# A change to a kernel

A Trainium2 kernel in Tile for eight cores. Each change is traced through the code before it is run; then its result is given, and at the end why.

## The inputs

From the reference program:

~~~python
kernel_name = 'mk_conv_preact_d2_conv_nhwc64_e7ce08'
_drawn_inputs = setup_float32
def setup_float32(seed: int = 0):
    np.random.seed(seed)
    _w = jnp.asarray
    def _rec_inputs():
        import jax
        import jax.numpy as jnp
        _gk = jax.random.key(0)
        x = -0.000125 + 0.9999 * jax.random.normal(jax.random.fold_in(_gk, 1), (8, 256, 256, 64), jnp.float32)
        return x
    x = _rec_inputs()
    def _L0_conv_setup():
        import jax, jax.numpy as jnp
        import numpy as np
        MODES = 12
        IN_C = 64
        OUT_C = 64
        key = jax.random.key(0)
        k1, k2, k3 = jax.random.split(key, 3)
        x = jax.random.normal(k1, (8, 256, 256, IN_C), dtype=jnp.float32)
        w_real = jax.random.normal(k2, (IN_C, OUT_C, MODES, MODES), dtype=jnp.float32) * 0.01
        w_imag = jax.random.normal(k3, (IN_C, OUT_C, MODES, MODES), dtype=jnp.float32) * 0.01
        return {'x': x, 'w_real': w_real, 'w_imag': w_imag}
    _L0_conv_all = _L0_conv_setup()
    _L0_conv_in = {k: v for k, v in _L0_conv_all.items() if k in ('w_real', 'w_imag', )}
    del _L0_conv_all
    def _L1_conv_setup():
        import jax, jax.numpy as jnp
        import numpy as np
        M0F, M0B, M1 = (16, 16, 17)
        key = jax.random.key(0)
        k1, k2, k3 = jax.random.split(key, 3)
        X = jax.random.normal(k1, (16, 128, 128, 64), dtype=jnp.float32)
        kernel_re = jax.random.uniform(k2, (32, 17, 64, 64), dtype=jnp.float32)
        kernel_im = jax.random.uniform(k3, (32, 17, 64, 64), dtype=jnp.float32)
        return {'X': X, 'kernel_re': kernel_re, 'kernel_im': kernel_im}
    _L1_conv_all = _L1_conv_setup()
    _L1_conv_in = {k: v for k, v in _L1_conv_all.items() if k in ('kernel_re', 'kernel_im', )}
    del _L1_conv_all
    return {
        "x": x,
        "L0_conv_w_real": _L0_conv_in["w_real"],
        "L0_conv_w_imag": _L0_conv_in["w_imag"],
        "L1_conv_kernel_re": _L1_conv_in["kernel_re"],
        "L1_conv_kernel_im": _L1_conv_in["kernel_im"],
    }
def setup_float32(seed=0):
    import zlib
    import numpy as np
    out = dict(_drawn_inputs(seed))
    spreads = {}
    factors = {'L0_conv_w_real': 4.281, 'L0_conv_w_imag': 4.268}
    for name, (base, spread) in spreads.items():
        noise = np.random.default_rng([zlib.crc32(name.encode()), seed]).standard_normal(out[name].shape)
        drawn = base * np.exp(spread * noise) if base else spread * noise
        out[name] = jnp.asarray(drawn.astype(out[name].dtype))
    for name, factor in factors.items():
        out[name] = (out[name] * factor).astype(out[name].dtype)
    return out
def setup_inputs():
    return {k: jnp.asarray(v).astype(jnp.bfloat16) for k, v in setup_float32(0).items()}
~~~

## The kernel

This version passes the check below.

~~~python
import ml_dtypes
import numpy as np
from concourse import bass, mybir
from concourse.libnrt import PhysicalAddress, get_dma_mask_from_physical, logical_to_physical_core_id
BF = mybir.dt.bfloat16
F32 = mybir.dt.float32
ALU = mybir.AluOpType
ACT = mybir.ActivationFunctionType
ET = mybir.EngineType
AX = mybir.AxisListType
N2 = 65536
GROUPS = [(0, 1), (2, 3, 4), (5, 6, 7)]
NG = len(GROUPS)
def input_shard_spec():
    return {"x": (None, None, ("core_a", "core_b", "hbm"), None)}
def _modes(s):
    if s == 0:
        return [0, 8, -16, -8], [("c", 0), ("s", 16), ("c", 8), ("s", 8), ("c", 16)]
    return [s, s + 8, -s, -(s + 8)], [("c", s), ("s", s), ("c", s + 8), ("s", s + 8), None]
def _hval(comp):
    h = np.arange(256)
    if comp is None:
        return np.zeros(256)
    t = 2 * np.pi * comp[1] * h / 256
    return np.cos(t) if comp[0] == "c" else np.sin(t)
def _offsets(cols):
    off, o = {}, 0
    for k, n in cols.items():
        off[k] = (o, o + n)
        o += n
    return off, o
_SIZES = sorted({len(g) for g in GROUPS})
_BF = {"hf": 80, "wfb": 136, "hi": 512, "idn": 128, "ones": 1}
_FF = {"pm": 64, "gm": 64, "f0": 1, "eps": 1}
for _n in _SIZES:
    _BF.update({f"cb{_n}": 32 * _n, f"wi{_n}": 32 * _n})
    _FF.update({f"selt{_n}": 2 * _n, f"cf{_n}": 24 * _n, f"cfz{_n}": 24 * _n, f"cz{_n}": 8 * _n,
                f"fd{_n}": 2 * _n, f"fx{_n}": 4 * _n, f"fz{_n}": 2 * _n, f"mask{_n}": 4 * _n})
def _tables():
    bo, bn = _offsets(_BF)
    fo, fn = _offsets(_FF)
    tb = np.zeros((8, 128, bn))
    tf = np.zeros((8, 128, fn), np.float32)
    hf = np.zeros((256, 8, 5))
    hi = np.zeros((8, 5, 256))
    for s in range(8):
        _, hc = _modes(s)
        for a in range(5):
            hf[:, s, a] = _hval(hc[a])
            hi[s, a] = _hval(hc[a])
    hf = hf.reshape(2, 128, 40).transpose(1, 0, 2).reshape(128, 80)
    hi = hi.reshape(40, 256)
    nn = np.arange(17)
    for s in range(8):
        ms, hc = _modes(s)
        def put(name, v):
            v = np.asarray(v).reshape(np.shape(v)[0], -1)
            tab, off = (tb, bo) if name in bo else (tf, fo)
            assert v.shape[1] == off[name][1] - off[name][0], name
            tab[s, : v.shape[0], off[name][0] : off[name][1]] = v
        w = 32 * s + np.arange(32)
        cs = np.stack([np.cos(2 * np.pi * np.outer(w, nn) / 256), np.sin(2 * np.pi * np.outer(w, nn) / 256)], -1)
        wfb = np.zeros((32, 4, 17, 2, 4))
        for c in range(4):
            wfb[:, c, :, :, c] = cs
        comb = np.zeros((2, 5, 4, 2))
        cf = np.zeros((4, 3, 2))
        for j, m in enumerate(ms):
            ac = hc.index(("c", abs(m)))
            sg = 1.0 if m >= 0 else -1.0
            comb[0, ac, j, 0] += 1
            comb[1, ac, j, 1] -= 1
            cf[j, 2 if ac == 4 else 0] = [1, -1]
            if m != 0:
                as_ = hc.index(("s", abs(m)))
                comb[0, as_, j, 1] -= sg
                comb[1, as_, j, 0] -= sg
                cf[j, 1] = [-sg, -sg]
        up_comb = np.stack([-comb[..., 1], comb[..., 0]], -1)
        lo, up = np.zeros((4, 2)), np.zeros((4, 2))
        for p in range(2):
            lo[p] = up[p] = 0.5
            lo[2 + p], up[2 + p] = [0.5, -0.5], [-0.5, 0.5]
        if s == 0:
            lo[0], up[0], lo[2], up[2] = [1, 0], [0, 1], 0, 0
        half = lambda a, b: np.concatenate([np.repeat(a.reshape(1, -1), 64, 0), np.repeat(b.reshape(1, -1), 64, 0)])
        f0 = 1.0 if s == 0 else 0.0
        g = np.kron(np.eye(32), np.ones((2, 2)))
        put("hf", hf)
        put("wfb", wfb.reshape(128, 136))
        hi2 = np.zeros((2, 40, 2, 256))
        for ch in range(2):
            hi2[ch, :, ch] = hi
        put("hi", hi2.reshape(80, 512))
        put("idn", np.eye(128))
        put("ones", np.ones((128, 1)))
        put("pm", np.concatenate([g, g]))
        put("gm", g)
        put("f0", np.full((128, 1), f0))
        put("eps", np.full((128, 1), 1e-5))
        for n in _SIZES:
            dup = lambda v: np.repeat(np.asarray(v, float)[..., None], n, -1)
            cb = np.zeros((n, 8, 5, 2, 2, 4, 2, n))
            wi = np.zeros((n, 17, 2, n, 32))
            for b in range(n):
                for hf_, c in enumerate((comb, up_comb)):
                    cb[b, :, :, hf_, :, :, :, b] = c.transpose(1, 0, 2, 3)[None]
                wi[b, :, :, b, :] = cs.transpose(1, 2, 0)
            put(f"cb{n}", cb.reshape(40 * n, 32 * n))
            put(f"wi{n}", wi.reshape(34 * n, 32 * n))
            put(f"selt{n}", np.tile(np.eye(2 * n), (8, 1)))
            put(f"cf{n}", half(dup(cf), dup(cf)) / 1.0)
            put(f"cfz{n}", half(dup(cf), dup(cf)) / N2)
            put(f"cz{n}", half(dup(lo), dup(up)) / 2)
            put(f"fd{n}", half(dup([f0, 0]), dup([0, f0])))
            put(f"fx{n}", -0.5 * half(dup([f0, 0, 0, f0]), dup([0, f0, -f0, 0])))
            put(f"fz{n}", half(dup([0.5 * f0 / N2, -0.5 * f0 / N2]), np.zeros(2 * n)))
            put(f"mask{n}", np.tile(dup([1.0, 1.0] + [1.0 if s < 4 else 0.0] * 2).reshape(1, -1), (128, 1)))
    return tb.astype(ml_dtypes.bfloat16), tf, bo, fo
def kernel(tc, ins, outs):
    nc = tc.nc
    x, out = ins["x"], outs[0]
    wre, wim = ins["L0_conv_w_real"], ins["L0_conv_w_imag"]
    kre, kim = ins["L1_conv_kernel_re"], ins["L1_conv_kernel_im"]
    tb_np, tf_np, bo, fo = _tables()
    tb_d = nc.inline_tensor(tb_np, name="tab_bf")
    tf_d = nc.inline_tensor(tf_np, name="tab_f")
    pid = nc.sync.partition_id()
    sync_dep = mybir.DependencyInfo(mybir.DependencyClass.Sync, mybir.DependencyReason.DATA)
    from contextlib import ExitStack
    with ExitStack() as es:
        P = lambda name, bufs=1, **kw: es.enter_context(tc.tile_pool(name=name, bufs=bufs, **kw))
        big = P("big")
        fw = P("fw", 2)
        fw1 = P("fw1")
        mx = P("mx", 2)
        ps = P("ps", 2, space=bass.MemoryType.PSUM)
        ps1 = P("ps1", 2, space=bass.MemoryType.PSUM)
        tb = big.tile([128, tb_np.shape[2]], BF, name="tb")
        tf = big.tile([128, tf_np.shape[2]], F32, name="tf")
        B = lambda k, p=128: tb[0:p, bo[k][0]:bo[k][1]]
        F = lambda k, p=128: tf[0:p, fo[k][0]:fo[k][1]]
        xt = [big.tile([128, 2, 2048], BF, name=f"xt{b}") for b in range(8)]
        slots = [big.tile([128, 2048], BF, name=f"slot{s}") for s in range(7)]
        cm = [big.tile([128, 2560], BF, name=f"cm{g}") for g in range(NG)]
        sr = [big.tile([16 * len(GROUPS[g]), 64], F32, name=f"sr{g}") for g in range(NG)]
        tr = [big.tile([16 * len(GROUPS[g]), 64], F32, name=f"tr{g}") for g in range(NG)]
        kt = big.tile([128, 4, 1152], BF, name="kt")
        ks = big.tile([128, 2, 2, 17, 64], BF, name="ks")
        w0r = big.tile([128, 2, 64, 12], BF, name="w0r")
        w0 = big.tile([128, 2, 12, 2, 64], BF, name="w0")
        cols = [big.tile([128, 2 * len(GROUPS[g])], F32, name=f"col{g}") for g in range(NG)]
        warm = big.tile([128, 1], F32, name="warm")
        issued = []
        def load(o, i, depth=3):
            d = nc.sync.dma_start(out=o, in_=i)
            if len(issued) >= depth:
                tc.add_manual_dep(d.ins, issued[-depth].ins.name, sync_dep, reason="bounded queue")
            issued.append(d)
        def load_x(b):
            for a in range(2):
                load(xt[b][:, a], x[b, a * 128:(a + 1) * 128].rearrange("h w c -> h (w c)"))
        def load_w():
            for p in range(2):
                for ri, w in enumerate((wre, wim)):
                    m = pid if p == 0 else (pid + 8) % 12
                    load(w0r[64 * ri:64 * ri + 64, p], w[:, :, bass.ds(m, 1), :].rearrange("c o m n -> c o (m n)"))
        def load_k():
            rows = {(0, 0): pid, (0, 1): 16 + (16 - pid) % 16, (1, 0): pid + 8, (1, 1): 24 - pid}
            for p in range(2):
                for pp in range(2):
                    for ri, k in enumerate((kre, kim)):
                        load(ks[64 * pp:64 * pp + 64, p, ri],
                             k[bass.ds(rows[p, pp], 1)].rearrange("x y i j -> (x y i) j").rearrange("(p k) j -> p k j", k=17))
        load(xt[0][:, 0], x[0, 0:128].rearrange("h w c -> h (w c)"))
        load(tb[:], tb_d[bass.ds(pid, 1)].rearrange("s p c -> (s p) c"))
        load(xt[0][:, 1], x[0, 128:256].rearrange("h w c -> h (w c)"))
        load(tf[:], tf_d[bass.ds(pid, 1)].rearrange("s p c -> (s p) c"))
        load_x(1)
        load_k()
        load_w()
        load_x(2)
        for b in range(3, 8):
            load_x(b)
        nc.scalar.activation(out=warm[:], in_=F("eps"), func=ACT.Sqrt)
        cc = es.enter_context(tc.collective(
            replica_groups=[list(range(8))], sems=3 * NG + 8,
            shared_outs=[t[:] for t in (*slots, *cm, *sr, *tr)]))
        sem_a, sem_t, sem_d = cc.sems[0:NG], cc.sems[NG:2 * NG], cc.sems[2 * NG:3 * NG]
        arr, credit = cc.sems[3 * NG:3 * NG + 7], cc.sems[3 * NG + 7]
        due = [0] * NG
        def prep_w():
            for p in range(2):
                (nc.scalar.copy if p == 0 else nc.vector.tensor_copy)(
                    out=w0[:, p], in_=w0r[:, p].rearrange("c o n -> c n o").unsqueeze(2).to_broadcast([128, 12, 2, 64]))
        def prep_k():
            for lo in range(0, 17, 4):
                hi = min(17, lo + 4)
                t = ps.tile([128, 4, 2, 128], BF, name="kps", tag="wf")
                for n in range(lo, hi):
                    for p in range(2):
                        for r in range(2):
                            nc.tensor.transpose(t[64 * r:64 * r + 64, n - lo, p, :], ks[:, p, r, n], B("idn"))
                for p in range(2):
                    o = kt[:, p::2, 0:1088].rearrange("k h (q n) -> k n h q", n=17)[:, lo:hi]
                    i = t[:, 0:hi - lo, p].rearrange("k n (h q) -> k n h q", h=2)
                    if p == 0:
                        nc.scalar.activation(out=o, in_=i, func=ACT.Copy, scale=2.0 / N2)
                    else:
                        nc.vector.tensor_scalar(out=o, in0=i, scalar1=2.0 / N2, scalar2=None, op0=ALU.mult)
        class Forward:
            def __init__(self, g, i):
                self.g, self.i, self.nb, self.xb = g, i, len(GROUPS[g]), xt[GROUPS[g][i]]
            def hdft(self, a):
                if a == 0:
                    self.fp = [ps.tile([128, 8, 40], F32, name="fps", tag="f1") for _ in range(2)]
                for cg in range(16):
                    nc.tensor.matmul(self.fp[cg // 8][:, cg % 8], lhsT=self.xb[:, a, cg:2048:16],
                                     rhs=B("hf")[:, 40 * a:40 * a + 40], start=a == 0 and cg % 8 == 0, stop=a == 1,
                                     skip_group_check=True)
            def hcopy(self):
                self.f1 = fw.tile([128, 16, 40], BF, name="f1")
                nc.vector.tensor_copy(out=self.f1[:, 0:8], in_=self.fp[0][:])
                nc.scalar.copy(out=self.f1[:, 8:16], in_=self.fp[1][:])
                self.ms = fw.tile([40, 34, 64], BF, name="ms")
            def wdft(self, lo, hi):
                for t in range(lo, hi):
                    q0, n = 3 * t, min(3, 16 - 3 * t)
                    wp = ps.tile([40, 3, 34, 4], F32, name="wps", tag="wf")
                    for q in range(n):
                        nc.tensor.matmul(wp[:, q].rearrange("s n c -> s (n c)"), lhsT=self.f1[:, q0 + q], rhs=B("wfb"),
                                         start=True, stop=True)
                    o = self.ms[:].rearrange("s n (c q) -> s q n c", c=4)[:, q0:q0 + n]
                    (nc.vector.tensor_copy if t % 2 else nc.scalar.copy)(out=o, in_=wp[:, 0:n])
            def send(self):
                due[self.g] += cc.remote_dma_broadcast_einops(
                    cm[self.g][40 * self.i:40 * self.i + 40, 0:2176], self.ms[:].rearrange("s n c -> s (n c)"),
                    remote_sem=sem_a[self.g], rearrange="R (S a) f -> S (R a) f", sizes={"a": 5})
            def square(self, a, eng):
                if a == 0:
                    self.sq = [None, None]
                sq = self.sq[a] = fw.tile([128, 2048], BF, name=f"sq{a}")
                if eng is nc.scalar:
                    nc.scalar.activation(out=sq[:], in_=self.xb[:, a], func=ACT.Square)
                else:
                    eng.tensor_mul(out=sq[:], in0=self.xb[:, a], in1=self.xb[:, a])
            def sums(self, a, sq):
                if a == 0 and not sq:
                    self.sps = ps1.tile([128, 512], F32, name="sps", tag="sums")
                src = self.sq[a] if sq else self.xb[:, a]
                c = 0 if sq else 1
                for q in range(16):
                    nc.tensor.matmul(self.sps[:, c:c + 1], lhsT=src[:, 128 * q:128 * q + 128], rhs=B("ones"),
                                     start=a == 0 and not sq and q == 0, stop=a == 1 and q == 15, skip_group_check=True)
            def col(self):
                nc.vector.tensor_copy(out=cols[self.g][:, self.i::self.nb], in_=self.sps[:, 0:2])
            def spectrum(self):
                self.hdft(0)
                self.hdft(1)
                self.hcopy()
                self.wdft(0, 6)
                self.send()
            def power(self):
                self.square(0, nc.scalar)
                self.square(1, nc.vector)
                for sq in (0, 1):
                    for a in range(2):
                        self.sums(a, sq)
                self.col()
        def stats(g):
            nb = len(GROUPS[g])
            sp2 = ps1.tile([128, 512], F32, name="sp2", tag="sums")
            nc.tensor.matmul(sp2[0:2 * nb, 0:64], lhsT=cols[g][:], rhs=F("pm"), start=True, stop=True)
            ss = mx.tile([2 * nb, 64], F32, name=f"ss{nb}", tag="ss")
            nc.vector.tensor_copy(out=ss[:], in_=sp2[0:2 * nb, 0:64])
            due[g] += cc.remote_dma_broadcast_einops(sr[g][:], ss[:], remote_sem=sem_a[g], repeat="R b f -> S (R b) f")
        def norm(nb, sxx, sx):
            msq = mx.tile([128, nb], F32, name=f"msq{nb}", tag="msq")
            nc.vector.scalar_tensor_tensor(out=msq[:], in0=sx, scalar=(0.5 / N2) ** 2, in1=sx, op0=ALU.mult, op1=ALU.mult)
            var = mx.tile([128, nb], F32, name=f"var{nb}", tag="var")
            nc.vector.scalar_tensor_tensor(out=var[:], in0=sxx, scalar=0.5 / N2, in1=msq[:], op0=ALU.mult, op1=ALU.subtract)
            sd = mx.tile([128, nb], F32, name=f"sd{nb}", tag="sd")
            nc.scalar.activation(out=sd[:], in_=var[:], func=ACT.Sqrt, bias=F("eps"))
            rs = mx.tile([128, nb], F32, name=f"rs{nb}", tag="rs")
            nc.vector.reciprocal(out=rs[:], in_=sd[:])
            return rs
        halves = [slice(0, 64), slice(64, 128)]
        keep = {}
        def change(g, nb, T, zv, xv):
            t1 = T([64, 12, 2, 2, nb], F32, "t1")
            nc.vector.scalar_tensor_tensor(out=t1[:].rearrange("k n p r b -> k n (p r b)"),
                                           in0=zv[0:64].rearrange("k n p r b -> k n (p r b)"), scalar=0.25,
                                           in1=xv[0:64, 0:12, 0:2].rearrange("k n p r b -> k n (p r b)"), op0=ALU.mult, op1=ALU.add)
            pr = T([64, 50, nb], F32, "pr")
            nc.vector.scalar_tensor_tensor(out=pr[:, 0:48], in0=zv[0:64].rearrange("k n p r b -> k (n p r) b"),
                                           scalar=2.0 / N2, in1=t1[:].rearrange("k n p r b -> k (n p r) b"),
                                           op0=ALU.mult, op1=ALU.mult)
            nc.vector.tensor_mul(out=pr[:, 48:50], in0=zv[0:64, 0, 0], in1=F(f"fz{nb}", 64).rearrange("k (r b) -> k r b", r=2))
            nc.vector.tensor_mul(out=pr[:, 48:50], in0=pr[:, 48:50], in1=zv[0:64, 0, 0])
            t2 = T([64, 2 * nb], F32, "t2")
            nc.vector.tensor_reduce(out=t2[:, 0:nb], in_=pr[:].rearrange("k e b -> k b e"), axis=AX.X, op=ALU.add)
            nc.vector.tensor_scalar(out=t2[:, nb:2 * nb], in0=zv[0:64, 0, 0, 0], scalar1=F("f0", 64), scalar2=None, op0=ALU.mult)
            tp = ps.tile([128, 512], F32, name="tp", tag="mix")
            nc.tensor.matmul(tp[0:2 * nb, 0:64], lhsT=t2[:], rhs=F("gm", 64), start=True, stop=True)
            tsd = T([2 * nb, 64], F32, "tsd")
            nc.vector.tensor_copy(out=tsd[:], in_=tp[0:2 * nb, 0:64])
            inc = cc.remote_dma_broadcast_einops(tr[g][:], tsd[:], remote_sem=sem_t[g], repeat="R k f -> S (R k) f")
            keep[g] = (inc,)
        def mix_a(g):
            nb = len(GROUPS[g])
            T = lambda shape, dt, name: mx.tile(shape, dt, name=f"{name}{nb}", tag=name)
            cc.wait_inc(sem_a[g], due[g], acquire=[cm[g][:], sr[g][:]])
            rv = cm[g][0:40 * nb, 0:2176].rearrange("k (n u c) -> k n u c", n=17, u=2)
            xp = ps.tile([128, 17, 4, 2, nb], F32, name="xp", tag="mix")
            w = 8 * nb
            for n in range(17):
                for u in range(2):
                    for i, h in enumerate(halves):
                        nc.tensor.matmul(xp[h, n].rearrange("k j r b -> k (j r b)"), lhsT=rv[:, n, u],
                                         rhs=B(f"cb{nb}", 40 * nb)[:, w * (2 * i + u):w * (2 * i + u) + w], start=u == 0, stop=u == 1)
            stp = ps.tile([128, 512], F32, name="stp", tag="mix")
            for h in halves:
                nc.tensor.matmul(stp[h, 0:2 * nb], lhsT=sr[g][:], rhs=F(f"selt{nb}", 16 * nb), start=True, stop=True)
            xh = T([128, 12, 2, 2, 2, nb], BF, "xh")
            nc.scalar.copy(out=xh[:, :, :, 0].rearrange("k n p r b -> k n p (r b)"),
                           in_=xp[:, 0:12, 0:2].rearrange("k n p r b -> k n p (r b)"))
            nc.vector.tensor_scalar(out=xh[:, :, :, 1, 0], in0=xp[:, 0:12, 0:2, 1], scalar1=-1.0, scalar2=None, op0=ALU.mult)
            nc.vector.tensor_copy(out=xh[:, :, :, 1, 1], in_=xp[:, 0:12, 0:2, 0])
            xv = T([128, 17, 4, 2, nb], F32, "xv")
            nc.scalar.copy(out=xv[:], in_=xp[:])
            st = T([128, 2 * nb], F32, "st")
            nc.vector.tensor_copy(out=st[:], in_=stp[:, 0:2 * nb])
            dc = T([128, 2, 2, nb], F32, "dc")
            nc.vector.tensor_mul(out=dc[:].rearrange("k i r b -> k (i r) b"), in0=F(f"fx{nb}").rearrange("k (e b) -> k e b", e=4),
                                 in1=st[:, nb:2 * nb].unsqueeze(1).to_broadcast([128, 4, nb]))
            nc.vector.tensor_add(out=xh[:, 0, 0, 0], in0=dc[:, 0], in1=xp[:, 0, 0])
            nc.vector.tensor_sub(out=xh[:, 0, 0, 1, 0], in0=dc[:, 1, 0], in1=xp[:, 0, 0, 1])
            nc.vector.tensor_add(out=xh[:, 0, 0, 1, 1], in0=dc[:, 1, 1], in1=xp[:, 0, 0, 0])
            zp = ps.tile([128, 12, 2, 2, 2 * nb], F32, name="zp", tag="mix")
            for n in list(range(1, 12)) + [0]:
                for p in (1, 0):
                    nc.tensor.matmul(zp[:, n, p].rearrange("k i e -> k (i e)"), lhsT=w0[:, p, n].rearrange("k d o -> k (d o)"),
                                     rhs=xh[:, n, p].rearrange("k i r b -> k (i r b)"), start=True, stop=True)
            rs = norm(nb, st[:, 0:nb], st[:, nb:2 * nb])
            rm = T([128, 2, 2 * nb], F32, "rm")
            nc.vector.tensor_mul(out=rm[:].rearrange("k p (r b) -> k (p r) b", r=2), in0=F(f"mask{nb}").rearrange("k (e b) -> k e b", e=4),
                                 in1=rs[:].unsqueeze(1).to_broadcast([128, 4, nb]))
            zv = T([128, 12, 2, 2, nb], F32, "zv")
            for i, h in enumerate(halves):
                nc.vector.tensor_mul(out=zv[h].rearrange("k n p r b -> k n p (r b)"), in0=zp[h, :, :, i],
                                     in1=rm[h].unsqueeze(1).to_broadcast([64, 12, 2, 2 * nb]))
                if i == 0:
                    change(g, nb, T, zv, xv)
            keep[g] += (st, xv, zv)
        def mix_x(g):
            nb = len(GROUPS[g])
            T = lambda shape, dt, name: mx.tile(shape, dt, name=f"{name}{nb}", tag=name)
            inc, st, xv, zv = keep[g]
            nc.vector.scalar_tensor_tensor(out=xv[:, 1:12, 0:2].rearrange("k n p r b -> k n (p r b)"),
                                           in0=zv[:, 1:12].rearrange("k n p r b -> k n (p r b)"), scalar=0.5,
                                           in1=xv[:, 1:12, 0:2].rearrange("k n p r b -> k n (p r b)"), op0=ALU.mult, op1=ALU.add)
            z0 = T([128, 2, 4 * nb], F32, "z0")
            nc.vector.tensor_mul(out=z0[:], in0=zv[:, 0].rearrange("k p r b -> k (p r b)").unsqueeze(1).to_broadcast([128, 2, 4 * nb]),
                                 in1=F(f"cz{nb}").rearrange("k (q e) -> k q e", q=2))
            x0 = xv[:, 0].rearrange("k j r b -> k (j r b)")
            nc.vector.scalar_tensor_tensor(out=x0, in0=x0, scalar=0.5, in1=z0[:].rearrange("k q e -> k (q e)"),
                                           op0=ALU.mult, op1=ALU.add)
            zd = T([64, 12, 2, 2, 2 * nb], BF, "zd")
            for p in range(2):
                nc.vector.tensor_mul(
                    out=zd[:, :, p], in0=zv[0:64, :, p].rearrange("k n r b -> k n (r b)").unsqueeze(2).to_broadcast([64, 12, 2, 2 * nb]),
                    in1=F(f"cfz{nb}", 64).rearrange("k (j t e) -> k j t e", j=4, t=3)[:, p, 0:2].unsqueeze(1).to_broadcast([64, 12, 2, 2 * nb]))
            keep[g] = st, xv, zd, inc
        def mix_b(g):
            nb = len(GROUPS[g])
            T = lambda shape, dt, name: mx.tile(shape, dt, name=f"{name}{nb}", tag=name)
            st, xv, zd, inc = keep[g]
            cc.wait_inc(sem_t[g], inc, acquire=[tr[g][:]])
            tq = ps.tile([128, 512], F32, name="tq", tag="mix")
            for h in halves:
                nc.tensor.matmul(tq[h, 0:2 * nb], lhsT=tr[g][:], rhs=F(f"selt{nb}", 16 * nb), start=True, stop=True)
            s1 = T([128, 2 * nb], F32, "s1")
            nc.vector.tensor_add(out=s1[:], in0=tq[:, 0:2 * nb], in1=st[:])
            rs1 = norm(nb, s1[:, 0:nb], s1[:, nb:2 * nb])
            dc1 = T([128, 2, nb], F32, "dc1")
            nc.vector.tensor_mul(out=dc1[:], in0=F(f"fd{nb}").rearrange("k (r b) -> k r b", r=2),
                                 in1=s1[:, nb:2 * nb].unsqueeze(1).to_broadcast([128, 2, nb]))
            nc.vector.scalar_tensor_tensor(out=xv[:, 0, 0], in0=dc1[:], scalar=-0.25, in1=xv[:, 0, 0], op0=ALU.mult, op1=ALU.add)
            cfr = T([128, 4, 3, 2 * nb], F32, "cfr")
            nc.vector.tensor_mul(out=cfr[:].rearrange("k j t (r b) -> k (j t r) b", b=nb),
                                 in0=F(f"cf{nb}").rearrange("k (q b) -> k q b", b=nb),
                                 in1=rs1[:].unsqueeze(1).to_broadcast([128, 24, nb]))
            xw = T([128, 4, 17, 3, 2 * nb], BF, "xw")
            for j in (2, 0, 1, 3):
                nt = 3 if j == 2 else 2
                nc.vector.tensor_mul(out=xw[:, j, :, 0:nt],
                                     in0=xv[:, :, j].rearrange("k n r b -> k n (r b)").unsqueeze(2).to_broadcast([128, 17, nt, 2 * nb]),
                                     in1=cfr[:, j, 0:nt].unsqueeze(1).to_broadcast([128, 17, nt, 2 * nb]))
            yq = ps.tile([128, 17, 5, 2 * nb], F32, name="yp", tag="mix")
            yp = yq[0:64]
            for j in (2, 0, 1, 3):
                nt = 3 if j == 2 else 2
                t0 = 3 * (j % 2)
                for n in range(17):
                    nc.tensor.matmul(yq[:, n, t0:t0 + nt].rearrange("k t e -> k (t e)"), lhsT=kt[:, j, 64 * n:64 * n + 128],
                                     rhs=xw[:, j, n, 0:nt].rearrange("k t e -> k (t e)"), start=n == 0 and j == 2, stop=False,
                                     skip_group_check=True)
                if j < 2:
                    nc.tensor.matmul(yp[:, 0:12, t0:t0 + 2], lhsT=B("idn")[0:64, 0:64],
                                     rhs=zd[:, :, j], start=False, stop=True, skip_group_check=True)
            db = T([64, 5, nb, 17, 2], BF, "db")
            ev = [nc.scalar.copy, nc.vector.tensor_copy]
            for p in range(2):
                v = yp.rearrange("k n t (r b) -> k t b n r", b=nb)
                ev[p](out=db[:, 2 * p], in_=v[:, 3 * p])
                for u in range(2):
                    ev[p](out=db[:, 2 * p + 1, :, :, u], in_=v[:, 3 * p + 1, :, :, 1 - u])
                if p == 0:
                    ev[1](out=db[:, 4], in_=v[:, 2])
            dp = ps.tile([34 * nb, 5, 64], F32, name="dp", tag="mix")
            for a in range(5):
                nc.tensor.matmul(dp[:, a], lhsT=db[:, a].rearrange("k b n u -> k (b n u)"), rhs=B("idn")[0:64, 0:64],
                                 start=True, stop=True)
            ds = T([34 * nb, 5, 64], BF, "ds")
            nc.vector.tensor_copy(out=ds[:], in_=dp[:])
            keep[g] = cc.remote_dma_broadcast_einops(cm[g][0:34 * nb, :].rearrange("k (R f) -> k R f", R=8),
                                                     ds[:].rearrange("k a c -> k (a c)"),
                                                     remote_sem=sem_d[g], repeat="R p f -> S p R f")
        def winverse(g):
            nb = len(GROUPS[g])
            cc.wait_inc(sem_d[g], keep[g], acquire=[cm[g][:]])
            dr = cm[g][0:34 * nb, :].rearrange("k (e d c) -> k c d e", e=40, d=2)
            dm = fw1.tile([34 * nb, 32, 2, 40], BF, name="dm")
            bt = keep[g] = fw1.tile([80, nb, 32, 32], BF, name=f"bt{nb}", tag="bt")
            m = 8 if nb <= 2 else 4
            ev = [nc.vector.tensor_copy, nc.scalar.copy]
            for q in range(4):
                ev[q % 2](out=dm[:, 8 * q:8 * q + 8], in_=dr[:, 8 * q:8 * q + 8])
            for q in range(32 // m):
                bp = ps.tile([80, m, nb, 32], F32, name="bps", tag="wf")
                for c in range(m):
                    nc.tensor.matmul(bp[:, c].rearrange("k b w -> k (b w)"), lhsT=dm[:, m * q + c].rearrange("k d e -> k (d e)"),
                                     rhs=B(f"wi{nb}", 34 * nb), start=True, stop=True)
                ev[q % 2](out=bt[:, :, :, m * q:m * q + m].rearrange("k b w c -> k c b w"), in_=bp[:])
        def hinverse(g, i):
            bt, xb = keep[g], xt[GROUPS[g][i]]
            for a in range(2):
                for ch in range(2):
                    for wh in range(2):
                        op = ps.tile([128, 16, 32], F32, name="ops", tag="f1")
                        sl = xb[:, a].rearrange("h (w c) -> h w c", c=64)[:, 16 * wh:16 * wh + 16, 32 * ch:32 * ch + 32]
                        h0 = 256 * ch + 128 * a
                        nc.tensor.matmul(op[:], lhsT=B("hi", 80)[:, h0:h0 + 128], rhs=bt[:, i, 16 * wh:16 * wh + 16],
                                         start=True, stop=wh == 0)
                        if wh:
                            nc.tensor.matmul(op[:], lhsT=B("idn"), rhs=sl, start=False, stop=True)
                            nc.scalar.copy(out=sl, in_=op[:])
                        else:
                            nc.vector.tensor_add(out=sl, in0=op[:], in1=sl)
        def outv(r, k):
            b, a = divmod(k, 2)
            return out[b, a * 128:(a + 1) * 128, 32 * r:32 * r + 32, :].rearrange("h w c -> h (w c)")
        def rounds(k0, k1):
            for arm in tc.SwitchCoreId([ET.Pool, ET.SP], n=512):
                rank = arm.logical % 8
                base = (arm.logical - rank) % 128
                phys = lambda r: logical_to_physical_core_id(base + r, arm.node_id_4, trn_type="TRN2")
                me = arm.pa.phys % 128
                stores = []
                def store(r, k, src):
                    d = nc.sync.dma_start(out=outv(r, k), in_=src)
                    if len(stores) >= 3:
                        tc.add_manual_dep(d.ins, stores[-3].ins.name, sync_dep, reason="bounded queue")
                    stores.append(d)
                for k in range(k0, k1):
                    b, a = divmod(k, 2)
                    if rank == 0:
                        if k > 0:
                            for s in range(1, 8):
                                pa = PhysicalAddress.from_phys(phys(s))
                                m = get_dma_mask_from_physical(me, phys(s))
                                cc.remote_sem_update(credit, pid=pa.pnc, routing_id=pa.rid, dma_engine_mask=m & -m,
                                                     release=[slots[s - 1][:]])
                        store(0, k, xt[b][:, a])
                        for s in range(1, 8):
                            m = get_dma_mask_from_physical(phys(s), me)
                            cc.wait_inc(arr[s - 1], bin(m).count("1"), acquire=[slots[s - 1][:]])
                            store(s, k, slots[s - 1][:])
                    else:
                        pa = PhysicalAddress.from_phys(phys(0))
                        if k > 0:
                            cc.wait_inc(credit, 1, block_collective=True)
                        cc.remote_dma(slots[rank - 1][:], xt[b][:, a], remote_sem=arr[rank - 1], pid=pa.pnc,
                                      routing_id=pa.rid, dma_engine_mask=get_dma_mask_from_physical(me, phys(0)))
        es.enter_context(tc.manual_schedule(engines={ET.PE, ET.Activation, ET.DVE, ET.Pool, ET.SP}))
        fa, fb = Forward(0, 0), Forward(0, 1)
        nc.vector.memset(kt[:, :, 1088:1152], 0.0)
        fa.hdft(0)
        fa.square(0, nc.scalar)
        fa.sums(0, 0)
        fa.sums(0, 1)
        fa.hdft(1)
        fa.square(1, nc.vector)
        fa.hcopy()
        fa.sums(1, 0)
        fa.sums(1, 1)
        fa.wdft(0, 2)
        fb.square(0, nc.gpsimd)
        fb.hdft(0)
        fa.wdft(2, 4)
        fb.hdft(1)
        fb.hcopy()
        fa.wdft(4, 6)
        fa.col()
        fa.send()
        fb.square(1, nc.gpsimd)
        fb.wdft(0, 6)
        fb.send()
        fb.sums(0, 0)
        fb.sums(1, 0)
        fb.sums(0, 1)
        fb.sums(1, 1)
        fb.col()
        stats(0)
        prep_k()
        prep_w()
        mix_a(0)
        mix_x(0)
        f2, f3, f4 = (Forward(1, i) for i in range(3))
        f5, f6, f7 = (Forward(2, i) for i in range(3))
        f2.hdft(0)
        f2.hdft(1)
        mix_b(0)
        f2.hcopy()
        f2.wdft(0, 6)
        f2.send()
        winverse(0)
        hinverse(0, 0)
        rounds(0, 1)
        hinverse(0, 1)
        f3.spectrum()
        rounds(1, 2)
        f2.power()
        f4.spectrum()
        f3.power()
        f4.power()
        stats(1)
        mix_a(1)
        mix_x(1)
        rounds(2, 3)
        f5.spectrum()
        mix_b(1)
        f5.power()
        rounds(3, 4)
        f6.spectrum()
        winverse(1)
        for i in range(3):
            hinverse(1, i)
        rounds(4, 5)
        f7.spectrum()
        rounds(5, 6)
        f6.power()
        f7.power()
        stats(2)
        mix_a(2)
        mix_x(2)
        rounds(6, 7)
        mix_b(2)
        rounds(7, 8)
        winverse(2)
        for i in range(3):
            hinverse(2, i)
        rounds(8, 16)
~~~

## The check

Each version is built for the chip and then run in the instruction-level simulator with its race detector on. The run must end, and the outputs must be finite and agree with the reference within bounds. A version can fail by a data race, a semaphore race, a deadlock, NaN or inf, wrong values, a read of memory that it has not written, or a refusal by the build. The simulator fills memory that was never written with NaN and refuses most reads of bytes that still belong to an earlier tile. Tile gives a tile its slot at its first write; tiles of one tag take their slots in the order in which the code first writes them, while other ready work may be reordered; a deadlock over slots is found when the kernel is built.

## Change 1, to the kernel above

~~~diff
--- before.py
+++ after.py
@@ -133,7 +133,7 @@
         big = P("big")
         fw = P("fw", 2)
         fw1 = P("fw1")
-        mx = P("mx", 2)
+        mx = P("mx", 1)
         ps = P("ps", 2, space=bass.MemoryType.PSUM)
         ps1 = P("ps1", 2, space=bass.MemoryType.PSUM)
         tb = big.tile([128, tb_np.shape[2]], BF, name="tb")
@@ -141,58 +141,51 @@
         B = lambda k, p=128: tb[0:p, bo[k][0]:bo[k][1]]
         F = lambda k, p=128: tf[0:p, fo[k][0]:fo[k][1]]
         xt = [big.tile([128, 2, 2048], BF, name=f"xt{b}") for b in range(8)]
-        slots = [big.tile([128, 2048], BF, name=f"slot{s}") for s in range(7)]
+        slots = [[big.tile([128, 2048], BF, name=f"slot{d}_{s}") for s in range(7)] for d in range(2)]
         cm = [big.tile([128, 2560], BF, name=f"cm{g}") for g in range(NG)]
         sr = [big.tile([16 * len(GROUPS[g]), 64], F32, name=f"sr{g}") for g in range(NG)]
         tr = [big.tile([16 * len(GROUPS[g]), 64], F32, name=f"tr{g}") for g in range(NG)]
         kt = big.tile([128, 4, 1152], BF, name="kt")
-        ks = big.tile([128, 2, 2, 17, 64], BF, name="ks")
-        w0r = big.tile([128, 2, 64, 12], BF, name="w0r")
+        ks = [[slots[1][2 * p + r][:, 0:1088].rearrange("k (n j) -> k n j", n=17) for r in range(2)] for p in range(2)]
+        w0r = [slots[1][4 + p][:, 0:768].rearrange("k (o n) -> k o n", n=12) for p in range(2)]
         w0 = big.tile([128, 2, 12, 2, 64], BF, name="w0")
         cols = [big.tile([128, 2 * len(GROUPS[g])], F32, name=f"col{g}") for g in range(NG)]
         warm = big.tile([128, 1], F32, name="warm")
         issued = []
-        def load(o, i, depth=3):
+        def load(o, i, depth=3, after=None):
             d = nc.sync.dma_start(out=o, in_=i)
             if len(issued) >= depth:
                 tc.add_manual_dep(d.ins, issued[-depth].ins.name, sync_dep, reason="bounded queue")
+            if after is not None:
+                tc.add_manual_dep(d.ins, after.ins.name, sync_dep, reason="exchange first")
             issued.append(d)
-        def load_x(b):
-            for a in range(2):
-                load(xt[b][:, a], x[b, a * 128:(a + 1) * 128].rearrange("h w c -> h (w c)"))
-        def load_w():
+        def load_x(b, halves=(0, 1), **kw):
+            for a in halves:
+                load(xt[b][:, a], x[b, a * 128:(a + 1) * 128].rearrange("h w c -> h (w c)"), **kw)
+        def load_w(**kw):
             for p in range(2):
                 for ri, w in enumerate((wre, wim)):
                     m = pid if p == 0 else (pid + 8) % 12
-                    load(w0r[64 * ri:64 * ri + 64, p], w[:, :, bass.ds(m, 1), :].rearrange("c o m n -> c o (m n)"))
-        def load_k():
+                    load(w0r[p][64 * ri:64 * ri + 64], w[:, :, bass.ds(m, 1), :].rearrange("c o m n -> c o (m n)"), **kw)
+        def load_k(**kw):
             rows = {(0, 0): pid, (0, 1): 16 + (16 - pid) % 16, (1, 0): pid + 8, (1, 1): 24 - pid}
             for p in range(2):
                 for pp in range(2):
                     for ri, k in enumerate((kre, kim)):
-                        load(ks[64 * pp:64 * pp + 64, p, ri],
-                             k[bass.ds(rows[p, pp], 1)].rearrange("x y i j -> (x y i) j").rearrange("(p k) j -> p k j", k=17))
-        load(xt[0][:, 0], x[0, 0:128].rearrange("h w c -> h (w c)"))
-        load(tb[:], tb_d[bass.ds(pid, 1)].rearrange("s p c -> (s p) c"))
-        load(xt[0][:, 1], x[0, 128:256].rearrange("h w c -> h (w c)"))
-        load(tf[:], tf_d[bass.ds(pid, 1)].rearrange("s p c -> (s p) c"))
-        load_x(1)
-        load_k()
-        load_w()
-        load_x(2)
-        for b in range(3, 8):
-            load_x(b)
+                        load(ks[p][ri][64 * pp:64 * pp + 64],
+                             k[bass.ds(rows[p, pp], 1)].rearrange("x y i j -> (x y i) j").rearrange("(p k) j -> p k j", k=17), **kw)
         nc.scalar.activation(out=warm[:], in_=F("eps"), func=ACT.Sqrt)
         cc = es.enter_context(tc.collective(
-            replica_groups=[list(range(8))], sems=3 * NG + 8,
-            shared_outs=[t[:] for t in (*slots, *cm, *sr, *tr)]))
+            replica_groups=[list(range(8))], sems=3 * NG + 16,
+            shared_outs=[t[:] for t in (*slots[0], *slots[1], *cm, *sr, *tr)]))
         sem_a, sem_t, sem_d = cc.sems[0:NG], cc.sems[NG:2 * NG], cc.sems[2 * NG:3 * NG]
-        arr, credit = cc.sems[3 * NG:3 * NG + 7], cc.sems[3 * NG + 7]
+        arr = [cc.sems[3 * NG + 8 * d:3 * NG + 8 * d + 7] for d in range(2)]
+        credit = [cc.sems[3 * NG + 8 * d + 7] for d in range(2)]
         due = [0] * NG
         def prep_w():
             for p in range(2):
                 (nc.scalar.copy if p == 0 else nc.vector.tensor_copy)(
-                    out=w0[:, p], in_=w0r[:, p].rearrange("c o n -> c n o").unsqueeze(2).to_broadcast([128, 12, 2, 64]))
+                    out=w0[:, p], in_=w0r[p].rearrange("c o n -> c n o").unsqueeze(2).to_broadcast([128, 12, 2, 64]))
         def prep_k():
             for lo in range(0, 17, 4):
                 hi = min(17, lo + 4)
@@ -200,7 +193,7 @@
                 for n in range(lo, hi):
                     for p in range(2):
                         for r in range(2):
-                            nc.tensor.transpose(t[64 * r:64 * r + 64, n - lo, p, :], ks[:, p, r, n], B("idn"))
+                            nc.tensor.transpose(t[64 * r:64 * r + 64, n - lo, p, :], ks[p][r][:, n], B("idn"))
                 for p in range(2):
                     o = kt[:, p::2, 0:1088].rearrange("k h (q n) -> k n h q", n=17)[:, lo:hi]
                     i = t[:, 0:hi - lo, p].rearrange("k n (h q) -> k n h q", h=2)
@@ -223,15 +216,15 @@
                 nc.vector.tensor_copy(out=self.f1[:, 0:8], in_=self.fp[0][:])
                 nc.scalar.copy(out=self.f1[:, 8:16], in_=self.fp[1][:])
                 self.ms = fw.tile([40, 34, 64], BF, name="ms")
-            def wdft(self, lo, hi):
+            def wdft(self, lo, hi, tags=("wf",)):
                 for t in range(lo, hi):
                     q0, n = 3 * t, min(3, 16 - 3 * t)
-                    wp = ps.tile([40, 3, 34, 4], F32, name="wps", tag="wf")
+                    wp = ps.tile([40, 3, 34, 4], F32, name="wps", tag=tags[t % len(tags)])
                     for q in range(n):
                         nc.tensor.matmul(wp[:, q].rearrange("s n c -> s (n c)"), lhsT=self.f1[:, q0 + q], rhs=B("wfb"),
                                          start=True, stop=True)
                     o = self.ms[:].rearrange("s n (c q) -> s q n c", c=4)[:, q0:q0 + n]
-                    (nc.vector.tensor_copy if t % 2 else nc.scalar.copy)(out=o, in_=wp[:, 0:n])
+                    self.last = (nc.vector.tensor_copy if t % 2 else nc.scalar.copy)(out=o, in_=wp[:, 0:n])
             def send(self):
                 due[self.g] += cc.remote_dma_broadcast_einops(
                     cm[self.g][40 * self.i:40 * self.i + 40, 0:2176], self.ms[:].rearrange("s n c -> s (n c)"),
@@ -285,7 +278,7 @@
             nc.vector.reciprocal(out=rs[:], in_=sd[:])
             return rs
         halves = [slice(0, 64), slice(64, 128)]
-        keep = {}
+        keep, marks = {}, {}
         def change(g, nb, T, zv, xv):
             t1 = T([64, 12, 2, 2, nb], F32, "t1")
             nc.vector.scalar_tensor_tensor(out=t1[:].rearrange("k n p r b -> k n (p r b)"),
@@ -303,7 +296,7 @@
             tp = ps.tile([128, 512], F32, name="tp", tag="mix")
             nc.tensor.matmul(tp[0:2 * nb, 0:64], lhsT=t2[:], rhs=F("gm", 64), start=True, stop=True)
             tsd = T([2 * nb, 64], F32, "tsd")
-            nc.vector.tensor_copy(out=tsd[:], in_=tp[0:2 * nb, 0:64])
+            marks["t", g] = nc.vector.tensor_copy(out=tsd[:], in_=tp[0:2 * nb, 0:64])
             inc = cc.remote_dma_broadcast_einops(tr[g][:], tsd[:], remote_sem=sem_t[g], repeat="R k f -> S (R k) f")
             keep[g] = (inc,)
         def mix_a(g):
@@ -422,7 +415,7 @@
                 nc.tensor.matmul(dp[:, a], lhsT=db[:, a].rearrange("k b n u -> k (b n u)"), rhs=B("idn")[0:64, 0:64],
                                  start=True, stop=True)
             ds = T([34 * nb, 5, 64], BF, "ds")
-            nc.vector.tensor_copy(out=ds[:], in_=dp[:])
+            marks["d", g] = nc.vector.tensor_copy(out=ds[:], in_=dp[:])
             keep[g] = cc.remote_dma_broadcast_einops(cm[g][0:34 * nb, :].rearrange("k (R f) -> k R f", R=8),
                                                      ds[:].rearrange("k a c -> k (a c)"),
                                                      remote_sem=sem_d[g], repeat="R p f -> S p R f")
@@ -437,7 +430,7 @@
             for q in range(4):
                 ev[q % 2](out=dm[:, 8 * q:8 * q + 8], in_=dr[:, 8 * q:8 * q + 8])
             for q in range(32 // m):
-                bp = ps.tile([80, m, nb, 32], F32, name="bps", tag="wf")
+                bp = ps.tile([80, m, nb, 32], F32, name="bps", tag=("wf", "mix")[q // 2 % 2])
                 for c in range(m):
                     nc.tensor.matmul(bp[:, c].rearrange("k b w -> k (b w)"), lhsT=dm[:, m * q + c].rearrange("k d e -> k (d e)"),
                                      rhs=B(f"wi{nb}", 34 * nb), start=True, stop=True)
@@ -445,18 +438,18 @@
         def hinverse(g, i):
             bt, xb = keep[g], xt[GROUPS[g][i]]
             for a in range(2):
-                for ch in range(2):
-                    for wh in range(2):
-                        op = ps.tile([128, 16, 32], F32, name="ops", tag="f1")
-                        sl = xb[:, a].rearrange("h (w c) -> h w c", c=64)[:, 16 * wh:16 * wh + 16, 32 * ch:32 * ch + 32]
-                        h0 = 256 * ch + 128 * a
-                        nc.tensor.matmul(op[:], lhsT=B("hi", 80)[:, h0:h0 + 128], rhs=bt[:, i, 16 * wh:16 * wh + 16],
-                                         start=True, stop=wh == 0)
-                        if wh:
-                            nc.tensor.matmul(op[:], lhsT=B("idn"), rhs=sl, start=False, stop=True)
-                            nc.scalar.copy(out=sl, in_=op[:])
-                        else:
-                            nc.vector.tensor_add(out=sl, in0=op[:], in1=sl)
+                for q in range(4):
+                    ch, wh = divmod(q, 2)
+                    op = ps.tile([128, 16, 32], F32, name="ops", tag=("f1", "wf")[q % 2])
+                    sl = xb[:, a].rearrange("h (w c) -> h w c", c=64)[:, 16 * wh:16 * wh + 16, 32 * ch:32 * ch + 32]
+                    h0 = 256 * ch + 128 * a
+                    nc.tensor.matmul(op[:], lhsT=B("hi", 80)[:, h0:h0 + 128], rhs=bt[:, i, 16 * wh:16 * wh + 16],
+                                     start=True, stop=q != 1)
+                    if q == 1:
+                        nc.tensor.matmul(op[:], lhsT=B("idn"), rhs=sl, start=False, stop=True)
+                        nc.scalar.copy(out=sl, in_=op[:])
+                    else:
+                        nc.vector.tensor_add(out=sl, in0=op[:], in1=sl)
         def outv(r, k):
             b, a = divmod(k, 2)
             return out[b, a * 128:(a + 1) * 128, 32 * r:32 * r + 32, :].rearrange("h w c -> h (w c)")
@@ -475,25 +468,33 @@
                 for k in range(k0, k1):
                     b, a = divmod(k, 2)
                     if rank == 0:
-                        if k > 0:
+                        d = (k + 1) % 2
+                        if k + 1 < 16:
                             for s in range(1, 8):
                                 pa = PhysicalAddress.from_phys(phys(s))
                                 m = get_dma_mask_from_physical(me, phys(s))
-                                cc.remote_sem_update(credit, pid=pa.pnc, routing_id=pa.rid, dma_engine_mask=m & -m,
-                                                     release=[slots[s - 1][:]])
+                                cc.remote_sem_update(credit[d], pid=pa.pnc, routing_id=pa.rid, dma_engine_mask=m & -m,
+                                                     release=[slots[d][s - 1][:]])
                         store(0, k, xt[b][:, a])
                         for s in range(1, 8):
                             m = get_dma_mask_from_physical(phys(s), me)
-                            cc.wait_inc(arr[s - 1], bin(m).count("1"), acquire=[slots[s - 1][:]])
-                            store(s, k, slots[s - 1][:])
+                            sl = slots[k % 2][s - 1]
+                            cc.wait_inc(arr[k % 2][s - 1], bin(m).count("1"), acquire=[sl[:]])
+                            store(s, k, sl[:])
                     else:
                         pa = PhysicalAddress.from_phys(phys(0))
                         if k > 0:
-                            cc.wait_inc(credit, 1, block_collective=True)
-                        cc.remote_dma(slots[rank - 1][:], xt[b][:, a], remote_sem=arr[rank - 1], pid=pa.pnc,
+                            cc.wait_inc(credit[k % 2], 1, block_collective=True)
+                        cc.remote_dma(slots[k % 2][rank - 1][:], xt[b][:, a], remote_sem=arr[k % 2][rank - 1], pid=pa.pnc,
                                       routing_id=pa.rid, dma_engine_mask=get_dma_mask_from_physical(me, phys(0)))
         es.enter_context(tc.manual_schedule(engines={ET.PE, ET.Activation, ET.DVE, ET.Pool, ET.SP}))
         fa, fb = Forward(0, 0), Forward(0, 1)
+        load_x(0, (0,), depth=8)
+        load(tb[:], tb_d[bass.ds(pid, 1)].rearrange("s p c -> (s p) c"), depth=8)
+        load_x(0, (1,), depth=8)
+        load(tf[:], tf_d[bass.ds(pid, 1)].rearrange("s p c -> (s p) c"), depth=8)
+        load_x(1, depth=8)
+        load_w(depth=8)
         nc.vector.memset(kt[:, :, 1088:1152], 0.0)
         fa.hdft(0)
         fa.square(0, nc.scalar)
@@ -505,69 +506,78 @@
         fa.sums(1, 0)
         fa.sums(1, 1)
         fa.wdft(0, 2)
-        fb.square(0, nc.gpsimd)
         fb.hdft(0)
         fa.wdft(2, 4)
+        fb.square(0, nc.scalar)
         fb.hdft(1)
+        fb.square(1, nc.gpsimd)
         fb.hcopy()
         fa.wdft(4, 6)
         fa.col()
         fa.send()
-        fb.square(1, nc.gpsimd)
-        fb.wdft(0, 6)
+        fb.wdft(0, 6, ("wf", "mix"))
         fb.send()
+        load_k(after=fb.last)
         fb.sums(0, 0)
         fb.sums(1, 0)
         fb.sums(0, 1)
         fb.sums(1, 1)
         fb.col()
         stats(0)
-        prep_k()
         prep_w()
-        mix_a(0)
-        mix_x(0)
         f2, f3, f4 = (Forward(1, i) for i in range(3))
         f5, f6, f7 = (Forward(2, i) for i in range(3))
+        load_x(2, (0,))
+        mix_a(0)
+        load_x(2, (1,), after=marks["t", 0])
+        load_x(3)
+        prep_k()
+        mix_x(0)
+        mix_b(0)
+        load_x(4, after=marks["d", 0])
+        for b in (5, 6, 7):
+            load_x(b)
         f2.hdft(0)
         f2.hdft(1)
-        mix_b(0)
         f2.hcopy()
-        f2.wdft(0, 6)
-        f2.send()
         winverse(0)
         hinverse(0, 0)
         rounds(0, 1)
         hinverse(0, 1)
+        rounds(1, 2)
+        f2.wdft(0, 6)
+        f2.send()
         f3.spectrum()
-        rounds(1, 2)
         f2.power()
         f4.spectrum()
         f3.power()
         f4.power()
         stats(1)
+        rounds(2, 3)
         mix_a(1)
         mix_x(1)
-        rounds(2, 3)
         f5.spectrum()
+        rounds(3, 4)
         mix_b(1)
         f5.power()
-        rounds(3, 4)
+        winverse(1)
+        hinverse(1, 0)
+        rounds(4, 5)
+        hinverse(1, 1)
+        hinverse(1, 2)
         f6.spectrum()
-        winverse(1)
-        for i in range(3):
-            hinverse(1, i)
-        rounds(4, 5)
+        rounds(5, 6)
         f7.spectrum()
-        rounds(5, 6)
         f6.power()
         f7.power()
         stats(2)
+        rounds(6, 7)
         mix_a(2)
         mix_x(2)
-        rounds(6, 7)
+        rounds(7, 8)
         mix_b(2)
-        rounds(7, 8)
+        rounds(8, 9)
         winverse(2)
         for i in range(3):
             hinverse(2, i)
-        rounds(8, 16)
+        rounds(9, 16)
~~~

### Trace

1. The diff, hunk by hunk.
   - Pool `mx` goes from 2 buffers to 1.
   - `slots` becomes two sets of seven. `ks` and `w0r` become views of `slots[1]`.
   - `load` gains `after`. The block of eager loads above `nc.scalar.activation(out=warm[:], ...)` is deleted.
   - `sems` becomes `3 * NG + 16`, with `arr` and `credit` kept per parity. `shared_outs` lists both slot sets.
   - `prep_w` and `prep_k` index the views. `wdft` takes `tags` and keeps `self.last`.
   - `marks` records two vector copies.
   - `bps` alternates between tags "wf" and "mix", and `ops` between "f1" and "wf".
   - `rounds` grants the next parity's credit one round ahead.
   - The schedule issues the loads of x0, tb, tf, x1 and w after `manual_schedule`, later loads between compute blocks, and moves calls about.

2. `mx` with one buffer. Does a tile that is still needed block its tag's next writer? `st`, `xv`, `zv`, `zd` of group 0 are last read in `mix_b(0)`, before `mix_a(1)`. Group 1's are last read in `mix_b(1)`, before `mix_a(2)`. `norm` is called in `mix_a` and again in `mix_b`; the first `rs` is read by `rm` before the second call. `ss` is rewritten by `stats(1)`, which waits for the earlier broadcast's read, and that broadcast depends on nothing later. No cycle appears.

3. Space per partition in bytes, rounded up to 32.
   - big: tb 2368, tf 1920, xt 65536, slots 57344, cm 15360, sr and tr 1536, kt 9216, w0 6144, cols 96, warm 32. Sum 159552.
   - fw: 2 × (1280 + 4352 + 4096 + 4096) = 27648.
   - fw1: 5120 + 6144 = 11264.
   - mx at nb = 3: ss 256, the four norm tiles 128, t1 576, pr 608, t2 32, tsd 256, xh 576, xv 1632, st 32, dc and rm 128, zv 576, z0 96, zd 576, s1 and dc1 64, cfr 288, xw 2464, db 1024, ds 640. Sum 9952.
   - The total is 208416. The Trainium skill, in its SBUF page, gives about 208 KiB usable, so this fits by about 4,400 bytes.
   - PSUM: tags f1, wf and mix, plus sums, at two banks each make 8. `bps` is at most 4·3·32·4 = 1536 bytes (8·2·32·4 = 2048 for nb = 2), which is one bank.

4. Views in `slots[1]`. `ks[p][r]` takes 1088 of 2048 columns of slots 0 to 3, and `w0r[p]` takes 768 of slots 4 and 5. The loads fill rows 0:64 and 64:128 of each, before `prep_k` and `prep_w` in code order. Could a peer overwrite them before they are read? The first remote write to `slots[1]` is in round 1, after `cc.wait_inc(credit[k % 2], 1, ...)`. That credit is sent by rank 0 in round 0 with `release=[slots[d][s - 1][:]]`, d = 1, and round 0 comes after `prep_k()` and `prep_w()`. The release covers their readers. Closed.

5. Semaphores. `arr[0]` is sems 9..15, `credit[0]` 16, `arr[1]` 17..23, `credit[1]` 24; the count is 25 = 9 + 16.
   - k = 0: rank 0 grants `credit[1]` and waits on `arr[0]`; peers send without credit.
   - k = 1: peers consume `credit[1]`; rank 0 grants `credit[0]` after round 0's stores from `slots[0]`.
   - k = 8: rank 0 grants `credit[1]`, which round 9 consumes.
   - k = 14: rank 0 grants `credit[1]`, the 15th grant. k = 15 grants none.
   - Grants (15) equal waits at k = 1..15. Could two grants of one parity meet one wait? The grant at k = 2 is released after round 1's stores from `slots[1]`, which follow that peer's arrival, which follows its first wait. Closed.

6. The deleted load block. In the old code `load(tf[:], tf_d[...])` stood above the line `nc.scalar.activation(out=warm[:], in_=F("eps"), func=ACT.Sqrt)`. After the change that line stays where it was, as an unchanged line right after the definition of `load_k`. The only write of `tf` is now `load(tf[:], ..., depth=8)`, which follows `es.enter_context(tc.manual_schedule(...))` and `fa, fb = Forward(0, 0), Forward(0, 1)`, far below.
   - Who writes `tf` before the activation reads column "eps"? Between `tf = big.tile(...)` and the activation stand only tile declarations, views and function definitions. `load`, `load_x`, `load_w` and `load_k` are defined there but not called.
   - Could Tile order the load ahead of the activation? Dependencies follow the traced order: the read is traced first, so the later load is a write after read and has to wait for the activation. Reordering cannot cure it.
   - Is `tf` allocated at all? A tile gets its slot at its first write, and at the read there has been none. Either the read meets a tile without data, or the simulator reads a never-written, NaN-filled column. That `warm` is used nowhere afterwards does not remove the read.
   This holds on every core and every schedule.

7. Other early reads. `fa.hdft(0)` reads `xt[0]` and `tb`, both loaded just above it. `fa.sums` reads "ones" in tb. `stats(0)` reads "pm", after the `tf` load. `prep_w` follows `load_w`. `f2.hdft` follows `load_x(2, ...)`. `load_k(after=fb.last)` has `fb.last` set by the last `wdft` trip. `marks["t", 0]` is set in `mix_a(0)` before its use, and `marks["d", 0]` in `mix_b(0)`. Only `warm` reads ahead of its writer.

8. `hinverse`. For q = 0, 2 and 3 one matmul has start and stop, then a vector add. For q = 1 the second matmul has stop, then a scalar copy. Each tile is a bank of 2048 bytes, and `sl` covers the same four blocks as before. Closed.

9. Order on SP. `load_x(4, after=marks["d", 0])` waits for a vector copy in `mix_b(0)`, which needs tr from all cores. Each core's tr broadcast follows `change`, which needs no later load: w0 comes from `load_w`, and `load_x(2, (1,))` stands after `mix_a(0)`. kt needs `load_k`, issued earlier. No cycle shows in the printed lines.

10. Weighing. Space, credits and the aliased slots hold. The one certain fault is step 6: the Sqrt warm-up reads "eps" in `tf` before any instruction has written `tf`. It is among the first instructions, so it is met before anything else. The forecast is a read of unwritten memory; NaN passing into `warm` is the other way the same read might be named, and a refusal at build the third.

Verdict before the run: it reads memory that it has not written, or goes out of bounds (chance of passing: 4 in 100).

### Result

The version read memory that it had not written, or went out of bounds.

~~~text
concourse.bass_interp.WorkerFailure: Worker process crashed during simulation: 1 (exit code 1), 2 (exit code 1), 3 (exit code 1), 4 (exit code 1), 5 (exit code 1), 6 (exit code 1), 8 (exit code 1)
Worker 1 raised RuntimeError: Attempt to read data for sbuf tensor tf_115 (id: 7) accessed memory that's uninitialized
(The other workers' errors are in this exception's `raised`, and on stderr.)
~~~

## Trying a fix

Step 6 of the trace found this: worker 1's message names tf_115, the table whose column "eps" the Sqrt warm-up reads before its only load. The repair tried here puts that read after the load. Moving the one warm-up line keeps the scheduled load order that the change introduced.

~~~diff
--- before.py
+++ after.py
@@ -175,5 +175,4 @@
                         load(ks[p][ri][64 * pp:64 * pp + 64],
                              k[bass.ds(rows[p, pp], 1)].rearrange("x y i j -> (x y i) j").rearrange("(p k) j -> p k j", k=17), **kw)
-        nc.scalar.activation(out=warm[:], in_=F("eps"), func=ACT.Sqrt)
         cc = es.enter_context(tc.collective(
             replica_groups=[list(range(8))], sems=3 * NG + 16,
@@ -496,4 +495,5 @@
         load_x(1, depth=8)
         load_w(depth=8)
+        nc.scalar.activation(out=warm[:], in_=F("eps"), func=ACT.Sqrt)
         nc.vector.memset(kt[:, :, 1088:1152], 0.0)
         fa.hdft(0)
~~~

The warm-up is now traced after the load of all of `tf`, so it waits for that data, and the load waits for no compute instruction. Tiles, semaphore counts and space stay the same. The early crash may have hidden a race, above all between the `ks` and `w0r` views and the remote writes to `slots[1]`, but the credit's release covers their readers, and grants match waits. Passing is likely. Chance of passing: 84 in 100.

The patched version passed the check.

The patched version passed, so the read of `tf` now has its writer ahead of it and the run met no second fault; it was not run on a chip. This cures the fault: the warm-up waits for the table. Against change 1 it gives up a warm-up that waits for no load, as the kernel before change 1 did too. On ScalarE the warm-up stands ahead of `fa.square(0, nc.scalar)`, which itself reads no `tf` but comes behind that load as well.

## Why change 1 failed

The deciding rule is the stated check: an activation may not read bytes of a float32 tile that were never written. Tile orders accesses as they are traced, so a load traced after a read can only wait for it. In the passing kernel the `tf` load stood above the warm-up, and that dependency protected the line.

On a chip the activation would take the square root of whatever bytes lay there. Its result goes to `warm`, which no later line reads, and the real `norm` calls come after the `tf` load. By the code the outputs would be unharmed, so only the checker objects (not run). The Trainium skill describes ScalarE special results for NaN as values, not faults.

The trace in hindsight. Step 6 decided it, by following `tf` from its single remaining load back to the earlier read. Recounted, the `mx` sum is 9952, the total 208416 and the margin about 4,400 bytes; credits are 15 grants for 15 waits. Step 2 is false in one detail: `zv` is last read in `mix_x`, since `mix_b` takes only `st, xv, zd, inc` from `keep[g]`. Its conclusion stands, because `mix_x(0)` and `mix_x(1)` also come before the next group's `mix_a`. The patched version keeps the space, the credits, the aliased slots and the load order of steps 3, 4, 5 and 9, and passes, which settles those doubts for the build and the simulator only. Step 10's two alternative namings did not occur.

To carry over. When a block of loads is moved down past code that stays in place, check every line left between the old and the new position for reads of the moved loads' tiles, warm-up instructions with unused results included.
